# A change to a kernel

A Trainium2 kernel in raw Bass. Each change is traced through the code before it is run; then its result is given, and at the end why.

## The inputs

From the reference program:

~~~python
kernel_name = 'mk_conv_seq_d1_conv_nhwc512_0f6552'
_drawn_inputs = setup_inputs
def setup_inputs(seed: int = 0):
    np.random.seed(seed)
    _w = jnp.asarray
    def _rec_inputs():
        import jax
        import jax.numpy as jnp
        _gk = jax.random.key(seed)
        x = -0.0001748 + 1 * jax.random.normal(jax.random.fold_in(_gk, 1), (16, 30, 30, 512), jnp.float32)
        return x
    x = _rec_inputs()
    def _L0_conv_setup():
        import jax, jax.numpy as jnp
        import numpy as np
        D_MODEL = 512
        NUM_HEADS = 8
        BIAS_SIZE = 2 * 30 - 1
        LN_EPS = 1e-05
        def _spatial_bias_matrix(spatial_bias, H, W):
            idx = jnp.arange(H * W)
            hh, ww = (idx // W, idx % W)
            dist = jnp.abs(hh[:, None] - hh[None, :]) + jnp.abs(ww[:, None] - ww[None, :])
            return spatial_bias[:, 0][dist]
        key = jax.random.key(seed)
        ks = jax.random.split(key, 12)
        d = D_MODEL
        s = 1.0 / np.sqrt(d)
        inp = {'x': jax.random.normal(ks[0], (16, 30, 30, d), dtype=jnp.float32), 'wq': jax.random.normal(ks[1], (d, d), dtype=jnp.float32) * s, 'bq': jnp.zeros((d,), jnp.float32), 'wk': jax.random.normal(ks[2], (d, d), dtype=jnp.float32) * s, 'bk': jnp.zeros((d,), jnp.float32), 'wv': jax.random.normal(ks[3], (d, d), dtype=jnp.float32) * s, 'bv': jnp.zeros((d,), jnp.float32), 'wo': jax.random.normal(ks[4], (d, d), dtype=jnp.float32) * s, 'bo': jnp.zeros((d,), jnp.float32), 'ln_gamma': jnp.ones((d,), jnp.float32), 'ln_beta': jnp.zeros((d,), jnp.float32), 'spatial_bias': jax.random.normal(ks[5], (BIAS_SIZE, BIAS_SIZE), dtype=jnp.float32) * 0.02}
        return inp
    _L0_conv_all = _L0_conv_setup()
    _L0_conv_in = {k: v for k, v in _L0_conv_all.items() if k in ('wq', 'bq', 'wk', 'bk', 'wv', 'bv', 'wo', 'bo', 'ln_gamma', 'ln_beta', 'spatial_bias', )}
    del _L0_conv_all
    return {
        "x": x,
        "L0_conv_wq": _L0_conv_in["wq"],
        "L0_conv_bq": _L0_conv_in["bq"],
        "L0_conv_wk": _L0_conv_in["wk"],
        "L0_conv_bk": _L0_conv_in["bk"],
        "L0_conv_wv": _L0_conv_in["wv"],
        "L0_conv_bv": _L0_conv_in["bv"],
        "L0_conv_wo": _L0_conv_in["wo"],
        "L0_conv_bo": _L0_conv_in["bo"],
        "L0_conv_ln_gamma": _L0_conv_in["ln_gamma"],
        "L0_conv_ln_beta": _L0_conv_in["ln_beta"],
        "L0_conv_spatial_bias": _L0_conv_in["spatial_bias"],
    }
def setup_inputs(seed=0):
    import zlib
    import numpy as np
    out = dict(_drawn_inputs(seed))
    spreads = {'L0_conv_bq': (0.0, 0.8),
     'L0_conv_bk': (0.0, 2.0),
     'L0_conv_bv': (0.0, 0.1),
     'L0_conv_bo': (0.0, 0.1),
     'L0_conv_ln_gamma': (1.0, 0.2),
     'L0_conv_ln_beta': (0.0, 0.1)}
    factors = {'L0_conv_spatial_bias': 39.002}
    for name, (base, spread) in spreads.items():
        noise = np.random.default_rng([zlib.crc32(name.encode()), seed]).standard_normal(out[name].shape)
        drawn = base * np.exp(spread * noise) if base else spread * noise
        out[name] = jnp.asarray(drawn.astype(out[name].dtype))
    for name, factor in factors.items():
        out[name] = (out[name] * factor).astype(out[name].dtype)
    return out
~~~

## The kernel

This version passes the check below. Parts that the changes do not touch are left out, as marked.

~~~python
from contextlib import ExitStack
import concourse.bass as bass
from concourse import mybir
F32 = mybir.dt.float32
F32R = mybir.dt.float32r
ALU = mybir.AluOpType
ACT = mybir.ActivationFunctionType
B, GRID, D, HEADS = 16, 30, 512, 8
S = GRID * GRID
DK = D // HEADS
TT = 128
FULL = S // TT
REST = S - FULL * TT
REST_ROWS = REST * B
NT = FULL + 1
HALF = S // 2
QUAD = 32
BLOCKS = -(-HALF // QUAD)
SK = BLOCKS * QUAD
KT = D // 128
PAIRS = HEADS // 2
PER_PAIR = GRID // 2
UNITS = PAIRS * PER_PAIR
PER_GROUP = 5
PAIR_GROUPS = -(-PER_PAIR // PER_GROUP)
GROUPS = PAIRS * PAIR_GROUPS
BIAS = 2 * GRID - 1
WIN = HALF // GRID + 2 * (PER_PAIR - 1)
EPS = 1e-5
BIG = 3.0e38
CLAMP = 80.0
PARTS = 3
TERMS = [(0, 0), (0, 1), (1, 0)]
KEY, QUERY = 0, 1
NEEDS = {0: (0, 1, 2), HALF // (2 * GRID): (3,)}
PIECES = [(KEY, 0), (KEY, 1), (QUERY, 0), (QUERY, 1)]
AHEAD = 6
RING = 7
STATS = 4
SLOTS = 4
END = UNITS + 10
PV_UNITS = [6, 10, 16, 20, 26, 30, 36, 40, 46, 50, 56, 60]
SPLIT_UNITS = [-3, -1, 3, 5, 9, 13, 15]
REST_UNIT = 3
LOAD_X = [19, 21, 25, 28, 31, 33, 35, 37]
X_UNITS = [26, 28, 30, 33, 35, 37, 39, 41]
STAGE_SLOT = [0, 1, 2, 3, 0, 1, 0]
STAGES = 4
LOADS = {5: (1, 0), 7: (1, 1), 9: (1, 2), 11: (1, 3), 21: (2, 0), 23: (2, 1), 25: (2, 2), 27: (2, 3),
         35: (3, 0), 37: (3, 1), 39: (3, 2), 41: (3, 3), 56: (4, 0), 57: (4, 1), 58: (4, 2), 59: (4, 3)}
FINAL_UNITS = [54, 54, 58, 58, 62, 62, 64, 64]
FINAL_EVICT = [57, 57, 61, 61, 64, 65, 66, 67]
def pv_groups(u):
    return [g for g, at in enumerate(PV_UNITS) if at == u]
def pieces(p, js=range(4)):
    return [("piece", p, j) for j in js]
def value(t):
    return ("value", t)
def out(t):
    return ("out", t)
GAPS = {2: [out(0)] + pieces(1, (2,)), 4: [out(1)] + pieces(1, (3,)), 8: [out(2)] + pieces(2, (0,)), 12: [out(3)] + pieces(2, (1,)),
        14: [out(4)] + pieces(2, (2,)), 18: [out(5)] + pieces(2, (3,)), 22: [out(6)] + pieces(3, (0,)), 24: pieces(3, (2, 1)),
        28: pieces(3, (3,)), 32: [value(0), value(1)], 34: [value(2)], 38: [value(3), value(4)], 42: [value(5), value(6)],
        44: pieces(4, (0,)), 48: pieces(4, (1, 2)), 52: pieces(4, (3,)), 54: pieces(5, (0,)), 58: pieces(5, (1,))}
SEQUENCE = [item for u in sorted(GAPS) for item in GAPS[u]]
EVICT = {item: u + (2 if n and item[0] != "out" else 1) for u in GAPS for n, item in enumerate(GAPS[u])}
XB = 128
X_BLOCKS = XB // QUAD
X_TILES = -(-S // XB)
BANK = {item: n % 2 for n, item in enumerate(SEQUENCE)}
EARLY = [j for j in range(4) if ("piece", PAIRS + 1, j) in SEQUENCE]
PROLOGUE = [("first_xt", t) for t in range(NT)] + pieces(4) + [value(t) for t in range(NT)] + pieces(5, EARLY) + [("bv_wo", 0)]
PROLOGUE_STEPS = {-6: [value(0), value(1), value(2)], -4: [value(3), value(4), value(5)],
                  -2: [value(6), value(7)] + pieces(5, EARLY) + [("bv_wo", 0)]}
def bank_of(item):
    if item[0] in ("first_xt", "final"):
        return item[1] % 2
    if item[0] == "bv_wo":
        return 0
    if item == value(FULL):
        return 1 - BANK[value(FULL - 1)]
    return BANK[item]
def wanted(item, first, last):
    if item[0] == "out":
        return not first
    if item[0] == "value" or item[0] == "piece" and item[1] >= PAIRS:
        return not last
    return True
def background(u, first, last):
    work = [item for item in GAPS.get(u, []) if wanted(item, first, last)]
    if last:
        work += [("final", t) for t in range(NT) if FINAL_UNITS[t] == u]
    return work
def order(first, last):
    return [w for u in range(END) for w in background(u, first, last)]
def evicted(u, first, last):
    items = [item for item in SEQUENCE if EVICT.get(item) == u and wanted(item, first, last)]
    if last:
        items += [("final", t) for t in range(NT) if FINAL_EVICT[t] == u]
    return items
def out_tiles(u, first, last):
    return [w for w in evicted(u, first, last) if w[0] in ("out", "final")]
def in_bank(items, bank):
    return [w for w in items if bank_of(w) == bank]
BANKS = 2
COUNTS = [[len(in_bank(PROLOGUE, bank)), len(in_bank(order(True, False), bank)),
           len(in_bank(order(False, False), bank))] for bank in range(BANKS)]
class Image:
    def __init__(self, b, first=False, last=False):
        self.b, self.first, self.last = b, first, last
        self.units = END if last else UNITS
        self.order = order(first, last)
    def start(self, bank):
        before, in_first, in_middle = COUNTS[bank]
        return before + (0 if self.first else (self.b - 1) * in_middle + in_first)
    def use(self, item):
        bank = bank_of(item)
        return self.start(bank) + in_bank(self.order, bank).index(item)
    def unit(self, u):
        return self.b * UNITS + u
    def pair(self, p):
        return self.b * PAIRS + p
    def group(self, g):
        return self.b * GROUPS + g
    def live(self, u):
        return not (self.first and u < 0) and not (self.last and u >= UNITS)
    def groups(self, u):
        before = [] if self.first else [(Before(self), g) for g in pv_groups(u + UNITS)]
        return before + [(self, g) for g in pv_groups(u) if u < UNITS or self.last]
    def background(self, u):
        return background(u, self.first, self.last)
    def evicted(self, u):
        return evicted(u, self.first, self.last) if u >= 0 else []
    def out_tiles(self, u):
        return [w for w in out_tiles(u, self.first, self.last) if w[0] == "out"] if u >= 0 else []
    def finals(self, u):
        return [w for w in out_tiles(u, self.first, self.last) if w[0] == "final"] if u >= 0 else []
class Prologue:
    b, first, last = -1, True, False
    def use(self, item):
        return in_bank(PROLOGUE, bank_of(item)).index(item)
    def pair(self, p):
        return p - PAIRS
def images(eng, body):
    im = Image(0, first=True)
    for u in range(-AHEAD, UNITS):
        body(im, u)
    for b in range(1, B - 1):
        im = Image(b)
        for u in range(UNITS):
            body(im, u)
    im = Image(B - 1, last=True)
    for u in range(END):
        body(im, u)
def known(n, least=0):
    return isinstance(n, int) and n <= least
def rows(t):
    return REST_ROWS if t == FULL else TT
def group_of_tile(t):
    return (TT * t + TT - 1) // (2 * GRID) // PER_GROUP
def tiles_to(gi):
    return min(FULL, -(-(gi + 1) * PER_GROUP * 2 * GRID // TT))
def x_rows(t):
    return min(XB, S - XB * t)
def x_tiles_to(token):
    return -(-token // XB)
def value_parts(t):
    a, e = TT * t, TT * t + TT
    if e <= HALF or a >= HALF:
        return [(a // HALF, a % HALF, 0, TT)]
    return [(0, a, 0, HALF - a), (1, 0, HALF - a, e - HALF)]
def x_slot(t):
    return (t + SLOTS - 1) % SLOTS
def slot_uses(i):
    return len([t for t in range(FULL) if t % SLOTS == i])
def group_units(g):
    return min(PER_GROUP, PER_PAIR - g % PAIR_GROUPS * PER_GROUP)
def attention_layernorm(nc, x, wq, bq, wk, bk, wv, bv, wo, bo, gamma, beta, spatial_bias, out):
    x_t = x.rearrange("b h w d -> b (h w) d")
    out_t = out.rearrange("b h w d -> b (h w) d")
    with ExitStack() as ctx:
        def sb(name, shape, dt=F32):
            return ctx.enter_context(nc.sbuf_tensor(name, shape, dt))
        def sem(name):
            return ctx.enter_context(nc.semaphore(name))
        def dram(name, shape, dt):
            return nc.dram_tensor(name, shape, dt, kind="Internal").ap()
# ... lines 188 to 193 left out
        wo_sb = sb("wo_sb", [128, 2, KT, D], F32R)
        window = sb("window", [128, WIN, GRID])
        with nc.sbuf_tensor("last_tokens", [TT, NT, D], F32) as last_tokens:
# ... lines 197 to 205 left out
        with nc.sbuf_tensor("x_turned", [128, 2, D], F32) as x_turned:
            pass
        ctx_split = sb("ctx_split", [128, 2, 2, PAIRS, TT], F32R)
# ... lines 209 to 239 left out
        def weight_view(flat_ap, at):
            return flat_ap[:, at:at + KT * D].rearrange("p (k n) -> p k n", k=KT)
# ... lines 242 to 248 left out
        s_ps = ctx.enter_context(nc.psum_tensor("s_ps", [128, 2, 2, 512], F32))
        pv_ps = ctx.enter_context(nc.psum_tensor("pv_ps", [128, 2, 512], F32))
        r_ps = ctx.enter_context(nc.psum_tensor("r_ps", [128, BANKS, 512], F32))
# ... lines 252 to 311 left out
        final_bias = sem("final_bias")
        final_hi = sem("final_hi")
        final_lo = sem("final_lo")
# ... lines 315 to 323 left out
        def first_x(t):
            if t < SLOTS:
                return x_nat[:, t, :]
            at = 2 * KT * D + (t - SLOTS) * D
            return turned_flat[0:TT, at:at + D]
        def y_of(t, final):
            return last_tokens[0:rows(t), t, :] if final else y[0:rows(t), t % SLOTS, :]
        def staged(im, t):
            n = rows(t)
            return turned_flat[0:n, t * D:t * D + D] if im is pro else (
                stage[0:n, STAGE_SLOT[t], :] if STAGE_SLOT[t] < 2 else stage_too[0:n, STAGE_SLOT[t] - 2, :])
        def context_of(t):
            if t == FULL:
                return ctx_rest[:, :, :, :].rearrange("p a i b -> p a (i b)")
            return ctx_sb[:, :, t * TT:t * TT + TT]
        def kept_to(i, tile):
            return sum(16 * len(value_parts(t)) for t in range(tile) if STAGE_SLOT[t] == i)
        def kept_in(i, images):
            return kept_to(i, FULL) * images
        def out_no(im, work):
            return FULL * (im.b if work[0] == "final" else im.b - 1) + work[1]
        def columns(half):
            return slice(half * HALF, (half + 1) * HALF)
        @block.sync
        def _(sp):
            def by_rows(w):
                return w.rearrange("(t p) n -> p t n", p=128)
# ... lines 351 to 371 left out
            for b in range(2):
                for r in range(2):
                    sp.dma_start(v_dram[b, r, HALF:SK, :], stage[0:SK - HALF, 0, :]).then_inc(v_padded, 16)
            def keep_split(kind, first, rest, src, kept):
                sp.wait_ge(lo_done[first], 1)
                for part in range(2):
                    sp.dma_start(w_split[0, :, kind, part, :, :], w_sb[:, kind, part, :, :].bitcast(F32)).then_inc(kept, 16)
                sp.wait_ge(lo_done[rest], 1)
                for p in range(1, PAIRS):
                    for part in range(2):
                        sp.dma_start(w_split[p, :, kind, part, :, :],
                                     src[:, part, :, 128 * p - 128:128 * p].bitcast(F32)).then_inc(kept, 16)
            keep_split(KEY, "wk0", "wk", wk_split, wk_kept)
            sp.dma_start(raw_wo, by_rows(wo)).then_inc(wo_raw, 16)
            def keep_value(im, t):
                sp.wait_ge(v_staged, FULL * (im.b + 1) + t + 1 + (im is not pro))
                if im.b > 0:
                    for i in range(2):
                        sp.wait_ge(v_in[i], 64 * PAIRS // 2 * im.b)
                if t == FULL:
                    sp.dma_start(v_rest.rearrange("i b d -> (i b) d"), staged(im, t)).then_inc(v_rest_kept, 16)
                else:
                    for half, j, r, n in value_parts(t):
                        sp.dma_start(v_dram[(im.b + 1) % 2, half, j:j + n, :], staged(im, t)[r:r + n, :]
                                     ).then_inc(v_kept[STAGE_SLOT[t]], 16)
            def rest_values(b):
                sp.wait_ge(v_rest_kept, 16)
                sp.dma_start(v_dram[b % 2, 1, HALF - REST:HALF, :], v_rest[:, b, :]).then_inc(v_rest_in, 16)
            def load_x(b, t, a):
                n = x_rows(t)
                blocks, m = -(-n // QUAD), min(QUAD, n)
                part = bass.AP(tensor=x.tensor, offset=x.offset + (b * S + XB * t) * D + QUAD * a,
                               ap=[[D, m], [128, KT], [QUAD * D, blocks], [1, QUAD]])
                sp.dma_start(x_nat[QUAD * a:QUAD * a + m, x_slot(t), 0:KT * blocks * QUAD].rearrange(
                    "p (k b c) -> p k b c", k=KT, b=blocks), part).then_inc(x_in[x_slot(t)], 16)
            def load_residual(b, t):
                sp.dma_start(y[:, t % SLOTS, :], x_t[b, t * TT:t * TT + TT, :]
                             ).then_inc(res_in[t % SLOTS], 16)
            def store(im, work):
                t, final = work[1], work[0] == "final"
                b = B - 1 if final else im.b - 1
                sp.wait_ge(shifted, out_no(im, work) + 1)
                if t == FULL:
                    for i in range(REST):
                        sp.dma_start(out_t[:, FULL * TT + i, :], y_of(t, final)[B * i:B * i + B, :]
                                     ).then_inc(stored[t % SLOTS], 16)
                else:
                    sp.dma_start(out_t[b, t * TT:t * TT + TT, :], y_of(t, final)).then_inc(stored[t % SLOTS], 16)
            def body(im, u):
                for work in im.evicted(u):
# ... lines 422 to 471 left out
        def _(pe):
            def bank_wait(im, use):
                bank, n = bank_of(use), im.use(use)
                if not known(n):
                    pe.wait_ge(bank_free[bank], n)
            def first_xt(t):
                use = ("first_xt", t)
                bank, tile, n = bank_of(use), first_x(t), rows(t)
                bank_wait(pro, use)
                pe.wait_ge(first_x_in[t], 16 * REST if t == FULL else 16)
                for k in range(KT):
                    last = pe.transpose(r_ps[:, bank, k * TT:k * TT + n], tile[0:n, 128 * k:128 * k + 128], ident[0:n, 0:n])
                last.then_inc(bank_full[bank], 1)
            def first_xt_ready(t):
                use = ("first_xt", t)
                pe.wait_ge(bank_free[bank_of(use)], pro.use(use) + 1)
            def piece(im, p, j):
                kind, half = PIECES[j]
                use = ("piece", p, j)
                bank, pair = bank_of(use), im.pair(p)
                bank_wait(im, use)
                if im is pro and j == 0:
                    first_xt_ready(NT - 2)
                    first_xt_ready(NT - 1)
                if p == PAIRS and im is not pro:
                    pe.wait_ge(x_lo, X_TILES * im.b + x_tiles_to(HALF * (half + 1)))
                if half == 0:
                    if known(pair):
                        pe.wait_ge(lo_done[("wk0", "wq0")[kind]], 1)
                    else:
                        pe.wait_ge(w_in[kind], 16 * pair)
                for k in range(KT):
                    for i, (a, c) in enumerate(TERMS):
                        last = pe.matmul(r_ps[:, bank, 0:HALF], w_sb[:, kind, a, k, :], xt[:, c, k, columns(half)],
                                         start=(k == 0 and i == 0), stop=(k == KT - 1 and i == PARTS - 1))
                last.then_inc(bank_full[bank], 1)
            def value_tile(im, t):
                bank = bank_of(("value", t))
                n, at = rows(t), TT * t
                bank_wait(im, ("value", t))
                if im is not pro:
                    pe.wait_ge(x_lo, X_TILES * im.b + x_tiles_to(at + TT))
                elif t == 0:
                    pe.wait_ge(lo_done["wv"], 1)
                for k in range(KT):
                    for i, (a, c) in enumerate(TERMS):
                        last = pe.matmul(r_ps[0:n, bank, :], rest_xt[:, a, k, :] if t == FULL else xt[:, a, k, at:at + n], wv_sb[:, c, k, :],
                                         start=(k == 0 and i == 0), stop=(k == KT - 1 and i == PARTS - 1))
                last.then_inc(bank_full[bank], 1)
            def bv_through_wo(im):
                use = ("bv_wo", 0)
                bank = bank_of(use)
                bank_wait(im, use)
                pe.wait_ge(bv_widened, KT)
                pe.wait_ge(wo_raw, 16)
                for k in range(KT):
                    last = pe.matmul(r_ps[0:TT, bank, :], bv_wide[:, k, :], raw_wo[:, k, :], start=(k == 0), stop=(k == KT - 1))
                last.then_inc(bank_full[bank], 1)
            def out_tile(im, work):
                t = work[1]
                bank = bank_of(work)
                bank_wait(im, work)
                if work[0] == "final":
                    pe.wait_ge(final_lo, t + 1)
                else:
                    pe.wait_ge(split_lo, out_no(im, work) + 1)
                for k in range(KT):
                    for i, (a, c) in enumerate(TERMS):
                        last = pe.matmul(r_ps[0:rows(t), bank, :], ctx_split[:, t % 2, a, k, 0:rows(t)], wo_sb[:, c, k, :],
                                         start=(k == 0 and i == 0), stop=(k == PAIRS - 1 and i == PARTS - 1))
                last.then_inc(bank_full[bank], 1)
            def work_on(im, work):
                if work[0] == "first_xt":
                    first_xt(work[1])
                elif work[0] == "piece":
                    piece(im, work[1], work[2])
                elif work[0] == "value":
                    value_tile(im, work[1])
                elif work[0] == "bv_wo":
                    bv_through_wo(im)
                else:
                    out_tile(im, work)
            def scores(im, u):
                p, v = divmod(u, PER_PAIR)
                unit = im.unit(u)
                if v in NEEDS:
                    of = im if p else pro if im.first else Image(im.b - 1, first=im.b == 1)
                    for bank in range(BANKS):
                        mine = pieces(p or PAIRS, [j for j in NEEDS[v] if p != 1 or j not in EARLY])
                        mine = [of.use(use) + 1 for use in mine if bank_of(use) == bank]
                        if mine:
                            pe.wait_ge(bank_free[bank], max(mine))
                        elif p == 1 and v == 0:
                            pe.wait_ge(bank_free[bank], im.start(bank))
                if not known(unit, 1):
                    pe.wait_ge(scores_min, 2 * (unit - 1))
                for a in range(2):
                    q0 = GRID * (2 * v + a)
                    for r in range(2):
                        row = 2 * QUAD * a + QUAD * r
                        for head in range(2):
                            d = slice(DK * head, DK * head + DK)
                            last = pe.matmul(s_ps[row:row + QUAD, u % 2, head, 0:HALF], q_sb[d, p % 2, q0:q0 + QUAD],
                                             k_sb[d, p % 2, columns(r)], start=True, stop=True, skip_group_check=True)
                last.then_inc(scores_full, 1)
            def context(im, g):
                p, gi = divmod(g, PAIR_GROUPS)
                n, group = group_units(g), im.group(g)
                pe.wait_ge(turned, im.unit(PER_PAIR * p + PER_GROUP * gi + n))
                if gi == 0:
                    pe.wait_ge(v_in[p % 2], 64 * (PAIRS // 2 * im.b + p // 2 + 1))
                if not known(group):
                    pe.wait_ge(ctx_kept, group)
                for j in range(BLOCKS):
                    for a in range(2):
                        half = slice(2 * QUAD * a, 2 * QUAD * a + 2 * QUAD)
                        for head in range(2):
                            d = slice(DK * head, DK * head + DK)
                            last = pe.matmul(pv_ps[d, a, 0:n * GRID].rearrange("d (u w) -> d u w", u=n),
                                             values[half, p % 2, j, d],
                                             prob_t[half, g % 2, 0:n, head, QUAD * j:QUAD * j + GRID],
                                             start=(j == 0), stop=(j == BLOCKS - 1), skip_group_check=True)
                last.then_inc(pv_full, 1)
            pe.wait_ge(ident_ok, 1)
            for t in range(NT):
                work_on(pro, ("first_xt", t))
            for work in pieces(4):
                work_on(pro, work)
            pe.wait_ge(q_cleared, 1)
            def body(im, u):
                if u % 2 == 0:
                    for x in (u + AHEAD, u + AHEAD + 1):
                        if im.live(x):
                            scores(im, x)
                if u < 0:
                    for work in PROLOGUE_STEPS.get(u, []):
                        work_on(pro, work)
                    return
                for of, g in im.groups(u):
                    context(of, g)
                for work in im.background(u):
                    work_on(im, work)
            images(pe, body)
        @block.scalar
        def _(act):
            def weight_hi(name, dst, src, scale=1.0):
                nc.scalar.activation(dst, src, ACT.Copy, scale=scale).then_inc(hi_done[name], 1)
            def by_rows(w):
                return w.rearrange("(t p) n -> p t n", p=128)
            def next_weights(kind, p):
                act.dma_start(w_sb[:, kind, :, :, :].bitcast(F32), w_split[(p + 1) % PAIRS, :, kind]
                              ).then_inc(w_in[kind], 16)
            def first_hi_of(t):
                m, bank = rows(t), bank_of(("first_xt", t))
                act.wait_ge(bank_full[bank], pro.use(("first_xt", t)) + 1)
                turned_x = r_ps[:, bank, 0:KT * TT].rearrange("p (k t) -> p k t", k=KT)[:, :, 0:m]
                if t == FULL:
                    nc.scalar.activation(xt[:, 0, :, FULL * TT:S], turned_x[:, :, 0:m:B], ACT.Copy)
                    nc.scalar.activation(rest_xt[:, 0, :, :], turned_x, ACT.Copy).then_inc(first_hi, 1)
                else:
                    nc.scalar.activation(xt[:, 0, :, t * TT:t * TT + m], turned_x, ACT.Copy).then_inc(first_hi, 1)
            def keep_piece(im, p, j):
                kind, half = PIECES[j]
                use = ("piece", p, j)
                bank, pair = bank_of(use), im.pair(p)
                if not known(pair, 1):
                    act.wait_ge(scores_full, PER_PAIR * (pair - 1))
                act.wait_ge(bank_full[bank], im.use(use) + 1)
                dst, bias = (q_sb, bq_col) if kind == QUERY else (k_sb, bk_col)
                nc.scalar.activation(dst[:, p % 2, columns(half)], r_ps[:, bank, 0:HALF], ACT.Identity,
                                     bias=bias[:, p % PAIRS:p % PAIRS + 1]).then_inc(bank_free[bank], 1)
                if half and not (im is pro and p == PAIRS) and not (im.last and p == PAIRS - 1):
                    next_weights(kind, p)
            def stage_value(im, t):
                use = ("value", t)
                bank = bank_of(use)
                n = rows(t)
                if im is pro and t == 0:
                    act.wait_ge(lo_done["wq"], 1)
# ... lines 651 to 659 left out
                act.wait_ge(bank_full[bank], im.use(use) + 1)
                nc.scalar.activation(staged(im, t), r_ps[0:n, bank, :], ACT.Copy).then_inc(bank_free[bank], 1)
                act.wait_ge(bank_free[bank], im.use(use) + 1)
                act.nop(nofuse=True).then_inc(v_staged, 1)
# ... lines 664 to 678 left out
            def exponentials(im, u):
                s = im.unit(u) // 2 % STATS
                for head in range(2):
                    c = u % 2 * 2 + head
                    act.wait_ge(scores_min, 2 * im.unit(u) + head + 1)
                    nc.scalar.activation(prob[:, im.unit(u) % RING, head, 0:HALF], prob[:, im.unit(u) % RING, head, 0:HALF], ACT.Exp,
                                         scale=-1.0, bias=own[:, s, 0, c:c + 1], accum_out=own[:, s, 1, c:c + 1]
                                         ).then_inc(exp_done, 1)
            def ratios(im, x):
                s = im.unit(x) // 2 % STATS
                act.wait_ge(lead_bound, im.unit(x) // 2 + 1)
                nc.scalar.activation(ratio[:, s, :], lead[:, s, :], ACT.Exp).then_inc(ratio_done, 1)
            def normalise(im, u):
                s = im.unit(u) // 2 % STATS
                act.wait_ge(weight_done, im.unit(u) // 2 + 1)
                for head in range(2):
                    c = u % 2 * 2 + head
                    nc.scalar.activation(prob[:, im.unit(u) % RING, head, 0:HALF], prob[:, im.unit(u) % RING, head, 0:HALF], ACT.Copy,
                                         scale=weight[:, s, c:c + 1]).then_inc(prob_done, 1)
            def keep_context(im, g):
# ... lines 699 to 708 left out
                nc.scalar.activation(
                    ctx_sb[:, p, q0:q0 + n * 2 * GRID].rearrange("d (u a w) -> d u a w", u=n, a=2),
                    pv_ps[:, :, 0:n * GRID].rearrange("d a (u w) -> d u a w", u=n), ACT.Copy).then_inc(ctx_kept, 1)
            def final_split(im, t):
                m = rows(t)
                if t == FULL:
                    act.wait_ge(ctx_rest_kept, B)
                else:
                    act.wait_ge(ctx_kept, GROUPS * im.b + GROUPS - PAIR_GROUPS + group_of_tile(t) + 1)
                use = ("final", t - 2) if t >= 2 else ("out", FULL - 1 - t)
                act.wait_ge(bank_full[bank_of(use)], im.use(use) + 1)
                nc.scalar.activation(ctx_split[:, t % 2, 0, :, 0:m], context_of(t), ACT.Copy).then_inc(final_hi, 1)
            q_scale = -float(DK) ** -0.5
            act.dma_start(raw_wq[:, :, 0:128], by_rows(wq)[:, :, 0:128]).then_inc(wq0_raw, 16)
# ... lines 723 to 747 left out
            def body(im, u):
# ... lines 749 to 783 left out
                if u in LOADS and not (im.last and LOADS[u][0] == PAIRS):
                    load_values(im, *LOADS[u])
                for t in range(NT):
                    if im.last and FINAL_UNITS[t] - 1 == u:
                        final_split(im, t)
            images(act, body)
        @block.vector
        def _(dve):
            pitch = grid.ap[0][0]
            centre = (GRID + 1) * BIAS + GRID - 1
            def quadrant(n):
                sh, sw = ((1, 1), (1, -1), (-1, 1), (-1, -1))[n]
                to = bass.AP(tensor=grid.tensor, offset=grid.offset + centre, ap=[[pitch, 1], [sh * BIAS, GRID], [sw, GRID]])
                by_distance = bass.AP(tensor=line_raw.tensor, offset=line_raw.offset, ap=[[pitch, 1], [1, GRID], [1, GRID]])
                dve.wait_ge(grid_made, n + 1)
                nc.vector.tensor_scalar(to, by_distance, -1.0, None, ALU.mult).then_inc(grid_made, 1)
            def weight_lo(name, dst, hi, src, scale=1.0):
                dve.wait_ge(hi_done[name], 1)
                nc.vector.scalar_tensor_tensor(out=dst, in0=src, scalar=scale, in1=hi.bitcast(F32), op0=ALU.mult,
                                               op1=ALU.subtract).then_inc(lo_done[name], 1)
            def first_lo_of(t):
                use = ("first_xt", t)
                m, bank = rows(t), bank_of(use)
                turned_x = r_ps[:, bank, 0:KT * TT].rearrange("p (k t) -> p k t", k=KT)[:, :, 0:m]
                dve.wait_ge(first_hi, t + 1)
                if t == FULL:
                    nc.vector.tensor_tensor(xt[:, 1, :, FULL * TT:S], turned_x[:, :, 0:m:B],
                                            xt[:, 0, :, FULL * TT:S].bitcast(F32), ALU.subtract)
                    nc.vector.tensor_tensor(rest_xt[:, 1, :, :], turned_x, rest_xt[:, 0, :, :].bitcast(F32), ALU.subtract
                                            ).then_inc(bank_free[bank], 1)
                else:
                    nc.vector.tensor_tensor(xt[:, 1, :, t * TT:t * TT + m], turned_x,
                                            xt[:, 0, :, t * TT:t * TT + m].bitcast(F32), ALU.subtract
                                            ).then_inc(bank_free[bank], 1)
            def turn_x(im, t):
                n, width = X_TILES * im.b + t, KT * QUAD * -(-x_rows(t) // QUAD)
                dve.wait_ge(x_in[x_slot(t)], 64 * (X_TILES // SLOTS * im.b + t // SLOTS + 1))
                if t == 0:
                    of, use = (pro, ("value", FULL)) if im.first else (im, ("out", FULL - 1))
                    dve.wait_ge(bank_full[bank_of(use)], of.use(use) + 1)
                if n >= 2:
                    dve.wait_ge(x_lo, n - 1)
                nc.vector.transpose(out=x_turned[:, t % 2, 0:width], in_=x_nat[:, x_slot(t), 0:width]).then_inc(x_turn, 1)
            def biased_scores(im, u):
                unit, v = im.unit(u), u % PER_PAIR
                s, w0 = im.unit(u) // 2 % STATS, WIN - HALF // GRID - 2 * v
                dve.wait_ge(scores_full, unit + 1)
                if not known(unit, RING - 1):
                    dve.wait_ge(turned, unit + 1 - RING)
                for head in range(2):
                    c = u % 2 * 2 + head
                    nc.vector.tensor_tensor_reduce(
                        prob[:, im.unit(u) % RING, head, 0:HALF], s_ps[:, u % 2, head, 0:HALF],
                        window[:, w0:w0 + HALF // GRID, :].rearrange("p a c -> p (a c)"),
                        1.0, BIG, ALU.add, ALU.min, own[:, s, 0, c:c + 1]).then_inc(scores_min, 1)
            def turn(im, u):
# ... lines 840 to 847 left out
                if v % PER_GROUP == 0 and not known(group, 1):
                    dve.wait_ge(pv_full, group - 1)
                nc.vector.transpose(out=prob_t[:, g % 2, v % PER_GROUP, :, :].rearrange("p h k -> p (h k)"),
                                    in_=prob[:, im.unit(u) % RING, :, :].rearrange("p h k -> p (h k)")).then_inc(turned, 1)
            def out_sum(im, work):
                t, final = work[1], work[0] == "final"
                y = y_of(t, final)
                i, m, n = t % SLOTS, rows(t), out_no(im, work) + 1
                bank, use = bank_of(work), im.use(work)
                dve.wait_ge(bank_full[bank], use + 1)
                if final:
                    dve.wait_ge(final_bias, t + 1)
                else:
                    dve.wait_ge(res_bias, n)
                nc.vector.tensor_tensor(y, r_ps[0:m, bank, :], y, ALU.add).then_inc(bank_free[bank], 1)
                dve.wait_ge(bank_free[bank], use + 1)
                nc.vector.bn_stats(stats[0:m, i, :], y).then_inc(stats_done, 1)
                dve.wait_ge(stats_done, n)
                nc.vector.bn_aggr(mean_var[0:m, i, :], stats[0:m, i, :]).then_inc(mean_done, 1)
                dve.wait_ge(mean_done, n)
                nc.vector.scalar_tensor_tensor(out=y, in0=y, scalar=mean_var[0:m, i, 0:1], in1=gamma_all[0:m, :],
                                               op0=ALU.subtract, op1=ALU.mult).then_inc(centred, 1)
            def out_norm(im, work):
                t, n = work[1], out_no(im, work) + 1
                i, m, y = t % SLOTS, rows(t), y_of(t, work[0] == "final")
                dve.wait_ge(centred, n)
                dve.wait_ge(rstd_done, n)
                nc.vector.scalar_tensor_tensor(out=y, in0=y, scalar=rstd[0:m, i:i + 1], in1=beta_all[0:m, :],
                                               op0=ALU.mult, op1=ALU.add).then_inc(shifted, 1)
            def final_split(im, t):
                m, src = rows(t), context_of(t)
                dve.wait_ge(final_hi, t + 1)
                nc.vector.tensor_tensor(ctx_split[:, t % 2, 1, :, 0:m], src, ctx_split[:, t % 2, 0, :, 0:m].bitcast(F32),
                                        ALU.subtract).then_inc(final_lo, 1)
            q_scale = -float(DK) ** -0.5
            dve.wait_ge(line_in, 16)
            nc.vector.memset(grid[:, 0:2 * BIAS], 0.0).then_inc(grid_made, 1)
            weight_lo("wk0", w_sb[:, KEY, 1, :, :], w_sb[:, KEY, 0, :, :], raw_wk[:, :, 0:128])
            for t in range(NT):
                first_lo_of(t)
                if t == 1:
                    weight_lo("wq0", w_sb[:, QUERY, 1, :, :], w_sb[:, QUERY, 0, :, :], raw_wq[:, :, 0:128], q_scale)
                if t % 2:
                    quadrant(t // 2)
            dve.wait_ge(columns_in, 48)
            nc.vector.tensor_scalar(bq_col[:, :], bq_col[:, :], q_scale, None, ALU.mult).then_inc(bq_scaled, 1)
            weight_lo("wv", wv_sb[:, 1, :, :], wv_sb[:, 0, :, :], raw_wv)
            weight_lo("wk", wk_split[:, 1], wk_split[:, 0], raw_wk[:, :, 128:D])
            weight_lo("wq", wq_split[:, 1], wq_split[:, 0], raw_wq[:, :, 128:D], q_scale)
            dve.wait_ge(ident_ok, 1)
            for k in range(KT):
                nc.vector.tensor_scalar(bv_wide[:, k, :], ident[:, 0:TT], 0.0, bv_col[:, k:k + 1], ALU.mult, ALU.add
                                        ).then_inc(bv_widened, 1)
            dve.wait_ge(lo_done["wv"], 1)
            dve.wait_ge(window_made, 1)
            nc.vector.memset(prob[:, :, :, HALF:SK], 0.0).then_inc(prob_cleared, 1)
            dve.wait_ge(prob_cleared, 1)
            def body(im, u):
# ... lines 906 to 909 left out
                for t in range(X_TILES):
                    if X_UNITS[t] - 1 == u and not im.last:
                        turn_x(im, t)
                if u < 0:
                    if u == -3:
                        weight_lo("wo", wo_sb[:, 1, :, :], wo_sb[:, 0, :, :], raw_wo)
                    if u == -1:
                        dve.wait_ge(small_in, 16 * 3)
                        use = ("bv_wo", 0)
                        bank = bank_of(use)
                        dve.wait_ge(bank_full[bank], pro.use(use) + 1)
                        nc.vector.tensor_tensor(bo_all[:, :], r_ps[0:TT, bank, :], bo_all[:, :], ALU.add
                                                ).then_inc(bank_free[bank], 1)
                        dve.wait_ge(bank_free[bank], pro.use(use) + 1)
                        dve.wait_ge(lo_done["wo"], 1)
                    return
                for work in im.evicted(u):
                    if work[0] in ("out", "final"):
                        out_sum(im, work)
                for work in im.out_tiles(u - 2) + im.finals(u - 1):
                    out_norm(im, work)
                for t in range(NT):
                    if im.last and FINAL_UNITS[t] - 1 == u:
                        final_split(im, t)
            images(dve, body)
        @block.gpsimd
        def _(pool):
            nc.gpsimd.memset(ident[:, :], 0.0).then_inc(ident_zero, 1)
            nc.gpsimd.memset(minus_half, -0.5).then_inc(ident_zero, 1)
            nc.gpsimd.memset(eps_col, EPS).then_inc(ident_zero, 1)
            nc.gpsimd.memset(minus_one[:, :], -1.0).then_inc(ident_zero, 1)
            pool.wait_ge(ident_zero, 4)
            nc.gpsimd.affine_select(out=ident[:, :], in_=ident[:, :], compare_op=ALU.not_equal, fill=1.0, base=0,
                                    pattern=[[-1, 128]], channel_multiplier=1).then_inc(ident_ok, 1)
            nc.gpsimd.memset(chunk, 0.0).then_inc(chunk_cleared, 1)
            nc.gpsimd.memset(q_sb[:, :, S:S + 2], 0.0).then_inc(q_cleared, 1)
            nc.gpsimd.memset(stage[:, :, :], 0.0).then_inc(pad_cleared, 1)
            pool.wait_ge(chunk_in, 64)
            mirrored = bass.AP(tensor=chunk.tensor, offset=chunk.offset + GRID - 1,
                               ap=[[chunk.ap[0][0], 128], [BIAS, WIN], [-1, GRID]])
            nc.gpsimd.tensor_copy(window[:, :, :], mirrored).then_inc(window_made, 1)
            def leads(im, x):
                s, n = im.unit(x) // 2 % STATS, im.unit(x) // 2 + 1
                pool.wait_ge(exp_done, 4 * n)
                if known(n, 1):
                    pool.wait_ge(window_made, 1)
                else:
                    pool.wait_ge(weight_done, n - 1)
                for a in range(4):
                    c = a ^ 1
                    nc.gpsimd.tensor_copy(other[QUAD * a:QUAD * a + QUAD, s, :, :], own[QUAD * c:QUAD * c + QUAD, s, :, :]
                                          ).then_inc(exchanged, 1)
                pool.wait_ge(exchanged, 4 * n)
                nc.gpsimd.tensor_tensor(lead[:, s, :], own[:, s, 0, :], other[:, s, 0, :], ALU.subtract
                                        ).then_inc(lead_found, 1)
                pool.wait_ge(lead_found, n)
                nc.gpsimd.tensor_scalar(lead[:, s, :], lead[:, s, :], CLAMP, None, ALU.min).then_inc(lead_bound, 1)
            def totals(im, x):
                s, n = im.unit(x) // 2 % STATS, im.unit(x) // 2 + 1
                pool.wait_ge(ratio_done, n)
                nc.gpsimd.tensor_tensor(total[:, s, :], ratio[:, s, :], other[:, s, 1, :], ALU.mult
                                        ).then_inc(other_scaled, 1)
                pool.wait_ge(other_scaled, n)
                nc.gpsimd.tensor_tensor(total[:, s, :], total[:, s, :], own[:, s, 1, :], ALU.add).then_inc(total_done, 1)
                pool.wait_ge(total_done, n)
                nc.gpsimd.tensor_tensor(weight[:, s, :], total[:, s, :], minus_one[:, :], ALU.pow).then_inc(weight_done, 1)
            def split_context(im, work):
                t, m, n = work[1], rows(work[1]), out_no(im, work)
                pool.wait_ge(ctx_kept, GROUPS * (im.b - 1) + GROUPS - PAIR_GROUPS + group_of_tile(t) + 1)
                if t >= 2:
                    use = (work[0], t - 2)
                    pool.wait_ge(bank_full[bank_of(use)], im.use(use) + 1)
                src = context_of(t)
                nc.gpsimd.tensor_copy(ctx_split[:, t % 2, 0, :, 0:m], src).then_inc(split_hi, 1)
                pool.wait_ge(split_hi, n + 1)
                nc.gpsimd.tensor_tensor(ctx_split[:, t % 2, 1, :, 0:m], src, ctx_split[:, t % 2, 0, :, 0:m].bitcast(F32),
                                        ALU.subtract).then_inc(split_lo, 1)
            def x_split_hi(im, t):
                n, m = X_TILES * im.b + t, x_rows(t)
                for half in range(2):
                    if t == (0, HALF // XB)[half]:
                        for j in (half, 2 + half):
                            use = ("piece", PAIRS - 1, j)
                            pool.wait_ge(bank_full[bank_of(use)], im.use(use) + 1)
                pool.wait_ge(x_turn, n + 1)
                turned_x = x_turned[:, t % 2, 0:KT * QUAD * -(-m // QUAD)].rearrange("p (k t) -> p k t", k=KT)[:, :, 0:m]
                nc.gpsimd.tensor_copy(xt[:, 0, :, XB * t:XB * t + m], turned_x).then_inc(x_hi, 1)
            def x_split_lo(im, t):
                n, m = X_TILES * im.b + t, x_rows(t)
                turned_x = x_turned[:, t % 2, 0:KT * QUAD * -(-m // QUAD)].rearrange("p (k t) -> p k t", k=KT)[:, :, 0:m]
                pool.wait_ge(x_hi, n + 1)
                nc.gpsimd.tensor_tensor(xt[:, 1, :, XB * t:XB * t + m], turned_x,
                                        xt[:, 0, :, XB * t:XB * t + m].bitcast(F32), ALU.subtract).then_inc(x_lo, 1)
            def keep_rest(b):
                pool.wait_ge(ctx_kept, GROUPS * (b + 1))
                nc.gpsimd.tensor_copy(ctx_rest[:, :, :, b], ctx_sb[:, :, FULL * TT:S]).then_inc(ctx_rest_kept, 1)
            def add_bias(im, work):
                t, final = work[1], work[0] == "final"
                y = y_of(t, final)
                if final:
                    pool.wait_ge(last_in[t], 16 * REST if t == FULL else 16)
                    nc.gpsimd.tensor_tensor(y, y, bo_all[0:rows(t), :], ALU.add).then_inc(final_bias, 1)
                else:
                    pool.wait_ge(res_in[t % SLOTS], 16 * (slot_uses(t % SLOTS) * (im.b - 1) + t // SLOTS + 1))
                    nc.gpsimd.tensor_tensor(y, y, bo_all[0:rows(t), :], ALU.add).then_inc(res_bias, 1)
            def reciprocal_std(im, work):
                t, n = work[1], out_no(im, work) + 1
                i, m = t % SLOTS, rows(t)
                pool.wait_ge(mean_done, n)
                nc.gpsimd.tensor_tensor(var_eps[0:m, i:i + 1], mean_var[0:m, i, 1:2], eps_col[0:m, :], ALU.add
                                        ).then_inc(eps_done, 1)
                pool.wait_ge(eps_done, n)
                nc.gpsimd.tensor_tensor(rstd[0:m, i:i + 1], var_eps[0:m, i:i + 1], minus_half[0:m, :], ALU.pow
                                        ).then_inc(rstd_done, 1)
            def body(im, u):
# ... lines 1025 to 1028 left out
                if u < 0:
                    if u == -1:
                        use = ("bv_wo", 0)
                        pool.wait_ge(bank_free[bank_of(use)], pro.use(use) + 1)
                    return
                for work in im.out_tiles(u - 1) + im.finals(u):
                    reciprocal_std(im, work)
                for t in range(X_TILES):
                    if X_UNITS[t] == u and not im.last:
                        x_split_hi(im, t)
                        x_split_lo(im, t)
                for work in (im.out_tiles(1) if u == 0 else []) + im.out_tiles(u + 2):
                    add_bias(im, work)
                if u == REST_UNIT and not im.first:
                    keep_rest(im.b - 1)
                if u == UNITS + 1 and im.last:
                    keep_rest(im.b)
                for t in range(FULL):
                    if SPLIT_UNITS[t] == u and not im.first:
                        split_context(im, ("out", t))
                    if SPLIT_UNITS[t] == u - UNITS and not im.last:
                        split_context(Image(im.b + 1), ("out", t))
                for t in range(NT):
                    if u == X_UNITS[-1] + t and im.last:
                        add_bias(im, ("final", t))
            images(pool, body)
class Before:
    def __init__(self, im):
        self.b, self.first = im.b - 1, im.b == 1
    def unit(self, u):
        return self.b * UNITS + u
    def pair(self, p):
        return self.b * PAIRS + p
    def group(self, g):
        return self.b * GROUPS + g
_INS = ["x", "L0_conv_wq", "L0_conv_bq", "L0_conv_wk", "L0_conv_bk", "L0_conv_wv", "L0_conv_bv", "L0_conv_wo",
        "L0_conv_bo", "L0_conv_ln_gamma", "L0_conv_ln_beta", "L0_conv_spatial_bias"]
def kernel(**inputs):
    import numpy as _np
    import concourse.bacc as _bacc
    from concourse import mybir as _mybir
    from concourse.bass_utils import run_bass_kernel_spmd as _run
    nc = _bacc.Bacc("TRN2", target_bir_lowering=False, num_devices=1)
    arrays, args = {}, []
    for name in _INS:
        a = _np.ascontiguousarray(inputs[name])
        arrays[f"in_{name}"] = a
        args.append(nc.dram_tensor(f"in_{name}", a.shape, _mybir.dt.from_np(a.dtype), kind="ExternalInput").ap())
    out = nc.dram_tensor("out", (B, GRID, GRID, D), _mybir.dt.float32, kind="ExternalOutput").ap()
# ... lines 1078 to 1081 left out
~~~

## The check

Each version is built for the chip and then run in the instruction-level simulator with its race detector on. The run must end, and the outputs must be finite and agree with the reference within bounds. A version can fail by a data race, a semaphore race, a deadlock, NaN or inf, wrong values, a read of memory that it has not written, or a refusal by the build. The simulator fills memory that was never written with NaN and refuses most reads of bytes that still belong to an earlier tile.

## Change 1, to the kernel above

~~~diff
--- before.py
+++ after.py
@@ -48,8 +48,9 @@
 STAGES = 4
 LOADS = {5: (1, 0), 7: (1, 1), 9: (1, 2), 11: (1, 3), 21: (2, 0), 23: (2, 1), 25: (2, 2), 27: (2, 3),
          35: (3, 0), 37: (3, 1), 39: (3, 2), 41: (3, 3), 56: (4, 0), 57: (4, 1), 58: (4, 2), 59: (4, 3)}
-FINAL_UNITS = [54, 54, 58, 58, 62, 62, 64, 64]
-FINAL_EVICT = [57, 57, 61, 61, 64, 65, 66, 67]
+FINAL_UNITS = [55, 55, 60, 60, 62, 63, 64, 65]
+WARM_UNITS = [38, 42, 44, 48, 52, 54]
+FINAL_EVICT = [60, 60, 62, 63, 64, 65, 66, 67]
 def pv_groups(u):
     return [g for g, at in enumerate(PV_UNITS) if at == u]
 def pieces(p, js=range(4)):
@@ -540,6 +541,13 @@
                         last = pe.matmul(r_ps[0:rows(t), bank, :], ctx_split[:, t % 2, a, k, 0:rows(t)], wo_sb[:, c, k, :],
                                          start=(k == 0 and i == 0), stop=(k == PAIRS - 1 and i == PARTS - 1))
                 last.then_inc(bank_full[bank], 1)
+            def warm(im, n):
+                bank = n % BANKS
+                bank_wait(im, ("final", bank))
+                for k in range(KT):
+                    for a, c in TERMS:
+                        pe.matmul(r_ps[:, bank, :], wo_sb[:, a, k, 0:128], wo_sb[:, c, k, :],
+                                  start=(k == 0 and (a, c) == TERMS[0]), stop=(k == KT - 1 and (a, c) == TERMS[-1]))
             def work_on(im, work):
                 if work[0] == "first_xt":
                     first_xt(work[1])
@@ -611,6 +619,8 @@
                     context(of, g)
                 for work in im.background(u):
                     work_on(im, work)
+                if im.last and u in WARM_UNITS:
+                    warm(im, WARM_UNITS.index(u))
             images(pe, body)
         @block.scalar
         def _(act):
@@ -874,11 +884,6 @@
                 dve.wait_ge(rstd_done, n)
                 nc.vector.scalar_tensor_tensor(out=y, in0=y, scalar=rstd[0:m, i:i + 1], in1=beta_all[0:m, :],
                                                op0=ALU.mult, op1=ALU.add).then_inc(shifted, 1)
-            def final_split(im, t):
-                m, src = rows(t), context_of(t)
-                dve.wait_ge(final_hi, t + 1)
-                nc.vector.tensor_tensor(ctx_split[:, t % 2, 1, :, 0:m], src, ctx_split[:, t % 2, 0, :, 0:m].bitcast(F32),
-                                        ALU.subtract).then_inc(final_lo, 1)
             q_scale = -float(DK) ** -0.5
             dve.wait_ge(line_in, 16)
             nc.vector.memset(grid[:, 0:2 * BIAS], 0.0).then_inc(grid_made, 1)
@@ -928,9 +933,6 @@
                         out_sum(im, work)
                 for work in im.out_tiles(u - 2) + im.finals(u - 1):
                     out_norm(im, work)
-                for t in range(NT):
-                    if im.last and FINAL_UNITS[t] - 1 == u:
-                        final_split(im, t)
             images(dve, body)
         @block.gpsimd
         def _(pool):
@@ -984,6 +986,11 @@
                 pool.wait_ge(split_hi, n + 1)
                 nc.gpsimd.tensor_tensor(ctx_split[:, t % 2, 1, :, 0:m], src, ctx_split[:, t % 2, 0, :, 0:m].bitcast(F32),
                                         ALU.subtract).then_inc(split_lo, 1)
+            def final_split(im, t):
+                m, src = rows(t), context_of(t)
+                pool.wait_ge(final_hi, t + 1)
+                nc.gpsimd.tensor_tensor(ctx_split[:, t % 2, 1, :, 0:m], src, ctx_split[:, t % 2, 0, :, 0:m].bitcast(F32),
+                                        ALU.subtract).then_inc(final_lo, 1)
             def x_split_hi(im, t):
                 n, m = X_TILES * im.b + t, x_rows(t)
                 for half in range(2):
@@ -1051,6 +1058,8 @@
                 for t in range(NT):
                     if u == X_UNITS[-1] + t and im.last:
                         add_bias(im, ("final", t))
+                    if u == FINAL_UNITS[t] - 1 and im.last:
+                        final_split(im, t)
             images(pool, body)
 class Before:
     def __init__(self, im):
~~~

### Trace

1. The diff by hunk.
   - Constants: `FINAL_UNITS` becomes [55,55,60,60,62,63,64,65], `FINAL_EVICT` becomes [60,60,62,63,64,65,66,67], and `WARM_UNITS` is new.
   - PE: `warm` writes `r_ps` bank n % 2 from `wo_sb`. It waits on `bank_free` and increments nothing.
   - PE body: one `warm` at the end of units 38, 42, 44, 48, 52, 54 of the last image.
   - Vector: `final_split` and its call are removed, with the wait on `final_hi`.
   - GpSimd: the same `final_split` is added, waiting `final_hi`, writing the lo half of `ctx_split`, and incrementing `final_lo`. It is called at `FINAL_UNITS[t] - 1`, after `add_bias`.

2. Bank counts for the last image. `BANK` alternates along `SEQUENCE`. Positions 0, 2, ..., 12 are out(0) to out(6). Position 14 is piece (3,2) and position 16 is piece (3,3), so bank 0 has nine uses. Bank 1 has pieces (1,2), (1,3), (2,0) to (2,3), (3,0), (3,1), eight uses. Values and pieces of p ≥ 4 are not wanted. So final 0 is use start+9 in bank 0 and final 1 is start+8 in bank 1. The finals then alternate, and `order` lists them 0..7 because `FINAL_UNITS` never decreases.

3. Can `warm` overwrite a bank that is still being read? `bank_wait(im, ("final", bank))` waits for start+9 or start+8, which is every earlier eviction of that bank. The last piece is issued at unit 28 and evicted at 29, before the first `warm` at 38. Each use waited for the earlier ones, so the count cannot be reached by another mix of increments. The readers are finished, and the bank-conflict suspicion closes on this wait.

4. Can a later reader meet a bank while `warm` writes it? The next reader is `out_sum(final 0)`, which waits `bank_full[bank] >= use + 1`. Only the final's own last matmul gives that increment, and it follows the warms on PE. The Trainium skill (TensorE page) states that matmuls start and complete in program order. The sixth `warm` (54, bank 1) therefore ends before final 1 (55). `final_split` on ACT for t = 0, 1 waits for out(6) and out(5), whose counts `warm` does not shift.

5. Is the operand set of `warm` legal and written? The stationary operand is `wo_sb[:, a, k, 0:128]` and the moving one is `wo_sb[:, c, k, :]`, 512 columns, both F32R. The output is 128 by 512 fp32, one bank. `a` and `c` are in {0,1}, and `wo_sb` has [2, KT, D] behind the partitions. The lo half was written by Vector at -3, and Vector waited `lo_done["wo"]` at -1; the hi half precedes that through `hi_done`. `warm` waits a `bank_free` count that includes Vector's evictions of out tiles in bank 0, and out tiles have read `wo_sb` on PE earlier. `start` is true only at k=0, first term; `stop` at k=3, last term. The group closes, and the final's `start` clears the bits.

6. Is the GpSimd subtraction legal and ordered? `ctx_split`, `ctx_sb` and `ctx_rest` are all SBUF; the engine does not touch PSUM. Its form equals that of `split_context`, with m = 64 for t = 7. The source and hi half: ACT waits `ctx_kept` (or `ctx_rest_kept >= B`), writes hi, and increments `final_hi`; GpSimd waits `final_hi >= t + 1`. For t = 7 its own `keep_rest` wrote `ctx_rest`, and that write passes through `ctx_rest_kept` to ACT and back, so the GpSimd core-skew hazard is closed by waits.

7. Is the lo half free to overwrite? For t = 0, slot 0 was last read by out(6); for t = 1, slot 1 by out(5). ACT waits both `bank_full` counts before incrementing `final_hi`. For t ≥ 2 it waits final t-2. PE reads lo after `final_lo >= t + 1`, now incremented by GpSimd alone. All eight increments come in t order, so the count is unambiguous.

8. Does Vector lose an ordering it needed? Its later operations use `r_ps`, `y`, `stats`, `mean_var`, `rstd`, `gamma_all`, `beta_all`, and, in `turn` up to unit 59, `prob` and `prob_t`. `out_sum` still waits `bank_full` and `final_bias`; `out_norm` still waits `centred` and `rstd_done`. None reads `ctx_split`.

9. Statistics slots under the new evictions. Final 0 is summed at 60 and normalised at 61, after `rstd_done`; slot 0 is reused by final 4 at 64. Final 1 goes 60/61 and final 5 comes at 65. Final 2 goes 62/63, final 6 at 66. Final 3 goes 63/64, final 7 at 67 and normalised at 68, below `END` = 70. GpSimd rewrites `rstd` only after the new `mean_done`, which Vector issues behind the old normalisation. The slots close.

10. Does the tail cycle?
   - t = 0, 1: ACT at 54 needs context group 9 (PE 50). GpSimd splits at 54, PE multiplies at 55.
   - t = 2, 3: ACT at 59 needs group 10 (PE 56) and finals 0, 1 (PE 55). GpSimd splits at 59. PE at 60 needs the Vector evictions of unit 60, which need only PE 55, `final_bias`, and Vector's own chain.
   - t = 4: ACT at 61 needs all 12 groups and final 2 (PE 60). GpSimd at 61 runs `keep_rest` first, which needs the same groups. PE at 62 needs the eviction of final 2 at 62.
   - t = 5: ACT 62 needs final 3 (PE 60); GpSimd 62 first does the reciprocal of final 2, which needs Vector 62. PE 63 needs Vector's eviction of final 3 at 63.
   - t = 6: ACT 63 needs final 4 (PE 62); PE 64 needs the eviction of final 4 at 64.
   - t = 7: ACT 64 needs final 5 (PE 63) and `ctx_rest_kept` from GpSimd 61; GpSimd 64 first needs final 4 from PE 62. PE 65 needs the eviction of final 5 at 65.
   
   Vector at 61, 63, 64 waits for reciprocals that GpSimd issued one unit earlier, at 62 and 63 ahead of that unit's split. No edge points to a later unit.

11. Can GpSimd, now blocked on ACT at 54 and 59, starve the softmax? Its `leads` and `totals` calls lie in left-out lines 1025 to 1028, and ACT's order in 749 to 783. The printed lines place the new split last in the GpSimd unit, so the unit's statistics precede it. A cycle would need ACT at unit u to wait for GpSimd at u+1 or later; no printed line shows that. The unit assignment is not visible, so this remains a residual risk.

12. Weighing. The final matmuls keep their contributions, and `warm` results are discarded by a new `start`. The riskiest new access is the write of `warm` into `r_ps`, closed by `bank_wait` before it and `bank_full` of the final after it. The remaining doubt is a deadlock through the hidden softmax schedule. A pass is the forecast.

Verdict before the run: it passes the check (chance of passing: 84 in 100).

### Result

The version passed the check.

## Why change 1 passed

A near version failed with a data race:

~~~text
PsumBankConflict: PSUM bank conflict (core 0): DVE READ(r_ps) and the earlier PE WRITE(r_ps) both use PSUM bank 6, partitions 0-31, and nothing orders them: the earlier instruction is PE instruction #24972 and engine DVE is only synchronized with PE instructions through #24960.
Prior Instruction I-29092 :  PE Matmult out=[dt.float32@r_ps_set:[[1024, 128], [1, 512]]] in=[dt.float32r@wo_sb_set+1536:[[4096, 128], [1, 512]], dt.float32r@wo_sb_set+3584:[[4096, 128], [1, 128]]] start_tensor_calc=False stop_tensor_calc=True tile_size=(128, 128) tile_position=(0, 0) 
[cut]
~~~

From that version to this one:

~~~diff
--- before.py
+++ after.py
@@ -50,5 +50,5 @@
          35: (3, 0), 37: (3, 1), 39: (3, 2), 41: (3, 3), 56: (4, 0), 57: (4, 1), 58: (4, 2), 59: (4, 3)}
 FINAL_UNITS = [55, 55, 60, 60, 62, 63, 64, 65]
-WARM_UNITS = [38, 42, 44, 48, 52, 54, 58]
+WARM_UNITS = [38, 42, 44, 48, 52, 54]
 FINAL_EVICT = [60, 60, 62, 63, 64, 65, 66, 67]
 def pv_groups(u):
~~~

The easiest place to break is the target of `warm`: a live `r_ps` bank, written with no increment on `bank_full`. Its guard, `bank_wait(im, ("final", bank))`, covers only evictions before the first final of that bank. The other half is `WARM_UNITS = [38, 42, 44, 48, 52, 54]`. Every warm issues before finals 0 and 1 at unit 55, and the Trainium skill states that matmuls start and complete in program order. `out_sum` waits for `bank_full`, which only the final's own last matmul raises, so its wait also orders Vector after the warms.

The near version added 58, index 6, so bank 0. Final 0 fills bank 0 at 55 and is evicted at 60. The seventh warm's wait was already met, so it overwrites final 0's product, and no increment orders it before the Vector read. The message shows this: PE wrote `r_ps` bank 0 from `wo_sb`, offsets 1536 and 3584 (k = 3, the two parts, term (1, 0), stop set), which is a warm's last matmul. Vector was synchronized through #24960, twelve short of #24972, and one warm is KT × 3 = 12 matmuls. The reader is likely `out_sum` of final 0; the message does not name it. The rule is the checker's PSUM bank ordering, shown by the message.

The trace in hindsight. The forecast was right. Step 4 decided it: the sixth warm at 54 precedes the finals at 55, and only the final's last matmul gives the `bank_full` count that Vector awaits. Step 3 closes the earlier side, nine uses in bank 0 and eight in bank 1, which recount correctly. Step 11 rested on left-out lines: whether GpSimd, held by `final_split` at 54 or 59, could starve the softmax. The pass settles that no deadlock arises in the simulated run. The result settles nothing about timing on the chip.

To carry over. When filler matmuls that raise no semaphore are added to a shared PSUM bank, check that each issues before the bank's next real result, since a wait on earlier evictions does not protect a result already waiting to be read.
